# Constant and loops of the first layer's dense node stage (two interleaved chains of block groups)

A Trainium2 kernel in raw Bass, reviewed for correctness before it was run.

## The reference

~~~python
import numpy as np
import jax
import jax.numpy as jnp
def _softmax(x, axis=-1):
    return jax.nn.softmax(x, axis=axis)
def _gelu(x):
    return jax.nn.gelu(x, approximate=True)
def _silu(x):
    return jax.nn.silu(x)
def _sigmoid(x):
    return jax.nn.sigmoid(x)
def _layernorm(x, axis=-1, eps=1e-05):
    m = jnp.mean(x, axis=axis, keepdims=True)
    v = jnp.var(x, axis=axis, keepdims=True)
    return (x - m) / jnp.sqrt(v + eps)
def _scatter_add(tgt, idx, src, axis=0):
    return tgt.at[idx].add(src)
def _segment_sum(src, seg, n):
    return jax.ops.segment_sum(src, seg, n)
kernel_name = 'mk_gnn_resnorm_d2_gnn_r8_04b5eb'
def setup_inputs(seed: int=0):
    np.random.seed(seed)
    _w = jnp.asarray
    def _rec_inputs():
        import jax
        import jax.numpy as jnp
        _gk = jax.random.key(seed)
        x = -0.0009044 + 1 * jax.random.normal(jax.random.fold_in(_gk, 1), (12500, 16), jnp.float32)
        _s = jax.random.randint(jax.random.fold_in(_gk, 2), (200000,), 0, 12500, jnp.int32)
        _d = jax.random.randint(jax.random.fold_in(_gk, 3), (200000,), 0, 12500, jnp.int32)
        _loop = jnp.arange(12500, dtype=jnp.int32)
        src = jnp.concatenate([_s, _d, _loop])
        dst = jnp.concatenate([_d, _s, _loop])
        _o = jnp.argsort(dst, stable=True)
        src = src[_o]
        dst = dst[_o]
        return (x, src, dst)
    x, src, dst = _rec_inputs()
    def _L0_gnn_setup():
        import jax, jax.numpy as jnp
        import numpy as np
        N_NODES = 12500
        N_EDGES = 200000
        def _sage_conv(x, edge_index, W_l, b, W_r, num_nodes):
            src, dst = (edge_index[0], edge_index[1])
            msg_sum = jax.ops.segment_sum(x[src], dst, num_segments=num_nodes)
            deg = jax.ops.segment_sum(jnp.ones((edge_index.shape[1],), x.dtype), dst, num_segments=num_nodes)
            agg = msg_sum / jnp.maximum(deg, 1.0)[:, None]
            return agg @ W_l + b + x @ W_r
        key = jax.random.key(seed)
        ks = jax.random.split(key, 8)
        x = jax.random.normal(ks[0], (N_NODES, 16), dtype=jnp.float32)
        edge_index = jax.random.randint(ks[1], (2, N_EDGES), 0, N_NODES, dtype=jnp.int64)
        s1 = 1.0 / np.sqrt(16.0)
        s2 = 1.0 / np.sqrt(32.0)
        W1_l = jax.random.normal(ks[2], (16, 32), dtype=jnp.float32) * s1
        b1 = jax.random.normal(ks[3], (32,), dtype=jnp.float32) * s1
        W1_r = jax.random.normal(ks[4], (16, 32), dtype=jnp.float32) * s1
        W2_l = jax.random.normal(ks[5], (32, 16), dtype=jnp.float32) * s2
        b2 = jax.random.normal(ks[6], (16,), dtype=jnp.float32) * s2
        W2_r = jax.random.normal(ks[7], (32, 16), dtype=jnp.float32) * s2
        return {'x': x, 'edge_index': edge_index, 'W1_l': W1_l, 'b1': b1, 'W1_r': W1_r, 'W2_l': W2_l, 'b2': b2, 'W2_r': W2_r}
    _L0_gnn_all = _L0_gnn_setup()
    _L0_gnn_in = {k: v for k, v in _L0_gnn_all.items() if k in ('W1_l', 'b1', 'W1_r', 'W2_l', 'b2', 'W2_r')}
    del _L0_gnn_all
    def _L1_gnn_setup():
        import jax, jax.numpy as jnp
        import numpy as np
        STALK_DIM = 16
        N_NODES = 6250
        N_EDGES = 50000
        HIDDEN = 64
        key = jax.random.key(seed)
        k1, k2, k3, k4 = jax.random.split(key, 4)
        d = STALK_DIM
        x = jax.random.normal(k1, (N_NODES, d), dtype=jnp.float32)
        edge_index = jax.random.randint(k2, (2, N_EDGES), 0, N_NODES, dtype=jnp.int64)
        W1 = jax.random.normal(k3, (HIDDEN, 2 * d), dtype=jnp.float32) * (1.0 / np.sqrt(2 * d))
        b1 = jnp.zeros((HIDDEN,), dtype=jnp.float32)
        W2 = jax.random.normal(k4, (d, HIDDEN), dtype=jnp.float32) * (1.0 / np.sqrt(HIDDEN))
        b2 = jnp.zeros((d,), dtype=jnp.float32)
        return {'x': x, 'edge_index': edge_index, 'W1': W1, 'b1': b1, 'W2': W2, 'b2': b2}
    _L1_gnn_all = _L1_gnn_setup()
    _L1_gnn_in = {k: v for k, v in _L1_gnn_all.items() if k in ('W1', 'b1', 'W2', 'b2')}
    del _L1_gnn_all
    return {'x': x, 'src': src, 'dst': dst, 'L0_gnn_W1_l': _L0_gnn_in['W1_l'], 'L0_gnn_b1': _L0_gnn_in['b1'], 'L0_gnn_W1_r': _L0_gnn_in['W1_r'], 'L0_gnn_W2_l': _L0_gnn_in['W2_l'], 'L0_gnn_b2': _L0_gnn_in['b2'], 'L0_gnn_W2_r': _L0_gnn_in['W2_r'], 'L1_gnn_W1': _L1_gnn_in['W1'], 'L1_gnn_b1': _L1_gnn_in['b1'], 'L1_gnn_W2': _L1_gnn_in['W2'], 'L1_gnn_b2': _L1_gnn_in['b2']}
def reference(x, src, dst, L0_gnn_W1_l, L0_gnn_b1, L0_gnn_W1_r, L0_gnn_W2_l, L0_gnn_b2, L0_gnn_W2_r, L1_gnn_W1, L1_gnn_b1, L1_gnn_W2, L1_gnn_b2):
    import jax
    import jax.numpy as jnp
    def _L0_gnn_ref(x, edge_index, W1_l, b1, W1_r, W2_l, b2, W2_r):
        import jax, jax.numpy as jnp
        import numpy as np
        N_NODES = 12500
        N_EDGES = 200000
        def _sage_conv(x, edge_index, W_l, b, W_r, num_nodes):
            src, dst = (edge_index[0], edge_index[1])
            msg_sum = jax.ops.segment_sum(x[src], dst, num_segments=num_nodes)
            deg = jax.ops.segment_sum(jnp.ones((edge_index.shape[1],), x.dtype), dst, num_segments=num_nodes)
            agg = msg_sum / jnp.maximum(deg, 1.0)[:, None]
            return agg @ W_l + b + x @ W_r
        n = x.shape[0]
        h = _sage_conv(x, edge_index, W1_l, b1, W1_r, n)
        h = jax.nn.relu(h)
        out = _sage_conv(h, edge_index, W2_l, b2, W2_r, n)
        return out
    def _L1_gnn_ref(x, edge_index, W1, b1, W2, b2):
        import jax, jax.numpy as jnp
        import numpy as np
        STALK_DIM = 16
        N_NODES = 6250
        N_EDGES = 50000
        HIDDEN = 64
        d = x.shape[1]
        n = x.shape[0]
        src, dst = (edge_index[0], edge_index[1])
        xs, xd = (x[src], x[dst])
        def reflection(a, b):
            h = jax.nn.relu(jnp.concatenate([a, b], axis=1) @ W1.T + b1)
            return h @ W2.T + b2
        def householder(v):
            vn = v / jnp.maximum(jnp.linalg.norm(v, axis=1, keepdims=True), 1e-12)
            return jnp.eye(d, dtype=v.dtype)[None] - 2.0 * vn[:, :, None] * vn[:, None, :]
        F_s = householder(reflection(xs, xd))
        F_d = householder(reflection(xd, xs))
        L_sd = -jnp.einsum('eki,ekj->eij', F_s, F_d)
        ones_e = jnp.ones(src.shape[0], dtype=x.dtype)
        deg = jnp.zeros(n, dtype=x.dtype).at[src].add(ones_e).at[dst].add(ones_e)
        deg_inv_sqrt = 1.0 / jnp.sqrt(jnp.maximum(deg, 1e-05))
        coef = deg_inv_sqrt[src] * deg_inv_sqrt[dst]
        msg_s = coef[:, None] * jnp.einsum('eij,ej->ei', L_sd, xd)
        msg_d = coef[:, None] * jnp.einsum('eji,ej->ei', L_sd, xs)
        out = x - jnp.zeros_like(x).at[src].add(msg_s) - jnp.zeros_like(x).at[dst].add(msg_d)
        return jax.nn.relu(out)
    edge_index = jnp.stack([src, dst])
    x = _layernorm(x + _L0_gnn_ref(x, edge_index, L0_gnn_W1_l, L0_gnn_b1, L0_gnn_W1_r, L0_gnn_W2_l, L0_gnn_b2, L0_gnn_W2_r), axis=-1)
    x = _layernorm(x + _L1_gnn_ref(x, edge_index, L1_gnn_W1, L1_gnn_b1, L1_gnn_W2, L1_gnn_b2), axis=-1)
    return x
_drawn_inputs = setup_inputs
def setup_inputs(seed=0):
    import zlib
    import numpy as np
    out = dict(_drawn_inputs(seed))
    spreads = {'L1_gnn_b1': (0.0, 0.8), 'L1_gnn_b2': (0.0, 0.658)}
    factors = {}
    for name, (base, spread) in spreads.items():
        noise = np.random.default_rng([zlib.crc32(name.encode()), seed]).standard_normal(out[name].shape)
        drawn = base * np.exp(spread * noise) if base else spread * noise
        out[name] = jnp.asarray(drawn.astype(out[name].dtype))
    for name, factor in factors.items():
        out[name] = (out[name] * factor).astype(out[name].dtype)
    return out
~~~

## The kernel before

This version passed the check below.

Parts that the change does not touch are left out, as marked.

~~~python
import concourse.bass as bass
from concourse import mybir
from contextlib import ExitStack
fp32 = mybir.dt.float32
bf16 = mybir.dt.bfloat16
i32 = mybir.dt.int32
ALU = mybir.AluOpType
ACT = mybir.ActivationFunctionType
AX = mybir.AxisListType.X
def up(n, m):
    return -(-n // m) * m
P = 128
F = 16
NODES = 12500
EDGES = 412500
BLOCKS = -(-NODES // P)
PAD_NODE = BLOCKS * P - 1
GROUP = 4
LANES = 2
GROUPS = up(-(-BLOCKS // GROUP), LANES)
NBP = GROUPS * GROUP
HID1, HID2 = 32, 64
CH = 8
PAIR = 2 * CH
QUAD = 4 * CH
NT0 = up(-(-EDGES // P), PAIR)
NT1 = up((EDGES + BLOCKS * (P - 1)) // P, QUAD)
NTL = NT1 + QUAD
NT2 = up((NT1 * P + BLOCKS * (P - 1)) // P, QUAD)
NTB = up(max(NTL, NT2), P)
HB = NT1 // QUAD
assert BLOCKS <= HB <= P
ROW = F + 1
PARTS = 3
MROW = (PARTS * F + 2) // 2
NO_LANE = 255
ROWS = -(-NTL // P)
assert NTL * P >= NT0 * P + BLOCKS * (P - 1) and ROWS * (3 * P + P // 2) <= CH * BLOCKS * F
BANK = 512
FILLS = 8
LN_EPS = 1e-5
NORM_EPS2 = 1e-24
class Chain:
    def __init__(self, eng, sem):
        self.eng, self.sem, self.n, self.base = eng, sem, 0, None
    def __call__(self, ins):
        ins.then_inc(self.sem, 1)
        self.n += 1
        self.eng.wait_ge(self.sem, self.n if self.base is None else self.base + self.n)
    def on(self, eng):
        self.eng = eng
        return self
    def turn(self, i, per_turn):
        self.base, self.n = i * per_turn, 0
def gnn(nc, x, src, dst, W1l, b1, W1r, W2l, b2, W2r, V1, c1, V2, c2, out):
    ctx = ExitStack()
    sems = {}
    def sem(name):
        sems[name] = ctx.enter_context(nc.semaphore(name))
        return sems[name]
    def sbuf(stack, name, shape, dt=fp32):
        return stack.enter_context(nc.sbuf_tensor(name, shape, dt))
    def banks(stack, name, n=1):
        return stack.enter_context(nc.psum_tensor(name, [P, n, BANK], fp32))
    def view(bank, n, m):
        return bank[:, 0:n * m].rearrange("p (n m) -> p n m", n=n)
    x_table = nc.dram_tensor("x_table", [BLOCKS * P, F], fp32).ap()
    h_table = nc.dram_tensor("h_table", [BLOCKS * P, F], fp32).ap()
    y_table = nc.dram_tensor("y_table", [BLOCKS * P, ROW], fp32).ap()
    given_list = nc.dram_tensor("given_list", [NT0 + 2, P], i32).ap()
    slot_list = nc.dram_tensor("slot_list", [P * NTL, 1], i32).ap()
    messages = nc.dram_tensor("messages", [P * NT2, MROW], fp32).ap()
    tile_block_dram = [nc.dram_tensor(f"tile_block_dram{n}", [NTB], i32).ap() for n in range(2)]
    with ctx:
        lane_row = sbuf(ctx, "lane_row", [P, P])
        part = sbuf(ctx, "part", [P, 1])
        ident = sbuf(ctx, "ident", [P, P])
        ident_b = sbuf(ctx, "ident_b", [P, P], bf16)
        ones_b = sbuf(ctx, "ones_b", [P, 1], bf16)
        before = sbuf(ctx, "before", [P, P])
        ones = sbuf(ctx, "ones", [P, P])
        zeros = sbuf(ctx, "zeros", [P, BANK])
        x_nodes = sbuf(ctx, "x_nodes", [P, NBP, F])
        h_nodes = sbuf(ctx, "h_nodes", [P, NBP, 2 * F])
        y_nodes = sbuf(ctx, "y_nodes", [P, NBP, ROW])
        y_parts = sbuf(ctx, "y_parts", [P, BLOCKS, PARTS, ROW], bf16)
        r_deg = sbuf(ctx, "r_deg", [P, BLOCKS])
        deg_sum = sbuf(ctx, "deg_sum", [P, BLOCKS])
        deg_dst = sbuf(ctx, "deg_dst", [P, BLOCKS])
        acc = sbuf(ctx, "acc", [P, CH, BLOCKS, F])
        hist = sbuf(ctx, "hist", [P, HB])
        first = sbuf(ctx, "first", [P, HB])
        tiles = sbuf(ctx, "tiles", [P, HB])
        ends = sbuf(ctx, "ends", [P, HB])
        total = sbuf(ctx, "total", [P, HB])
        tile_block = sbuf(ctx, "tile_block", [1, NTB], i32)
        tile_block2 = sbuf(ctx, "tile_block2", [1, NTB], i32)
        src_node = sbuf(ctx, "src_node", [P, NTL], i32)
        src_lane = sbuf(ctx, "src_lane", [P, NTL], bf16)
        src_block = sbuf(ctx, "src_block", [P, NTL], bf16)
        dst_lane = sbuf(ctx, "dst_lane", [P, NTL], bf16)
        address = sbuf(ctx, "address", [P, NT1], i32)
        shift = sbuf(ctx, "shift", [P, P])
        order_flag = sbuf(ctx, "order_flag", [P, 1], i32)
        w1 = sbuf(ctx, "w1", [P, GROUP, HID1])
        w2 = sbuf(ctx, "w2", [HID1, 2 * F])
        b1c = sbuf(ctx, "b1c", [HID1, 1])
        b2r = sbuf(ctx, "b2r", [P, F])
        v1 = sbuf(ctx, "v1", [P, GROUP, P])
        v1c = sbuf(ctx, "v1c", [P, 1])
        v2 = sbuf(ctx, "v2", [P, 2 * F])
        v2r = sbuf(ctx, "v2r", [P, 2 * F])
        s_vec = sem("s_vec")
        vec_chain = Chain(None, s_vec)
        s_const, s_fill, s_load, s_w = sem("s_const"), sem("s_fill"), sem("s_load"), sem("s_w")
# ... lines 116 to 120 left out
        with nc.Block() as block:
# ... lines 122 to 170 left out
            def _(act):
                act.wait_ge(s_fill, 1)
                v1t = V1.rearrange("h k -> k h")
                loads = [(w2[:, 0:F], W2l), (w2[:, F:2 * F], W2r), (b1c[:, :], b1.rearrange("(h o) -> h o", o=1)),
# ... lines 175 to 179 left out
                         (v2r[:, 0:F], c2.partition_broadcast(P)), (v2r[:, F:2 * F], c2.partition_broadcast(P))]
                for g in range(GROUP):
                    r = 2 * F * g
                    loads += [(w1[r:r + F, g, :], W1l), (w1[r + F:r + 2 * F, g, :], W1r),
# ... lines 184 to 195 left out
        class Rank:
# ... lines 197 to 202 left out
            def count_block(self, dve, h):
                dve.wait_ge(self.s_hist, h + 1)
                nc.vector.tensor_scalar(mask[:, 0:self.n], self.block_of, lane_row[:, bass.ds(h, 1)], 0.0,
                                        ALU.is_equal, ALU.add, accum_out=hist[:, bass.ds(h, 1)]
                                        ).then_inc(self.s_hist, 1)
            def slots_of_block(self, h):
                self.steps.turn(h, 3)
                n = self.n
                return (
                    lambda dve: self.steps.on(dve)(nc.vector.tensor_scalar(
                        mask[:, 0:n], self.block_of, lane_row[:, bass.ds(h, 1)], None, ALU.is_equal)),
                    lambda dve: self.steps.on(dve)(nc.vector.tensor_tensor_scan(
                        count[:, 0:n], mask[:, 0:n], mask[:, 0:n], first[:, bass.ds(h, 1)], ALU.add, ALU.max)),
                    lambda dve: (dve.sem_inc(self.s_rtick), self.steps.on(dve)(nc.vector.copy_predicated(
                        slot[:, 0:n], mask[:, 0:n].bitcast(mybir.dt.int16), count[:, 0:n]))),
                )
            def place_blocks(self, counted):
# ... lines 220 to 225 left out
                tbi = sbuf(own, f"tbi{self.tag}", [P, NTB // P], i32)
                both = view(banks(own, f"both{self.tag}")[:, 0, :], 2, HB)
                with nc.Block() as block:
                    @block.gpsimd
# ... lines 230 to 284 left out
        own = ExitStack()
        next_ps = banks(own, "next_ps")
        some_ps = banks(own, "some_ps")
        first_block = sbuf(own, "first_block", [P, 1])
        viol = sbuf(own, "viol", [P, 2])
# ... lines 290 to 352 left out
        pay_v = sbuf(order, "pay_v", [P, 2, CH], i32)
        flat_ps = banks(order, "flat_ps", -(-ROWS * P // BANK))[:, :, :].rearrange("p a l -> p (a l)")
        line = acc_flat[:, 0:ROWS * 2 * P].rearrange("p (g l) -> p g l", l=2 * P)
        RUN = ROWS * 2 * P
# ... lines 357 to 420 left out
        with nc.Block() as block:
# ... lines 422 to 439 left out
            def _(act):
                def payload(at, b):
                    nc.scalar.copy(pay_i[:, b, :], address[:, bass.ds(at + b * CH, CH)])
                    nc.scalar.copy(pay_v[:, b, :], src_node[:, bass.ds(at + b * CH, CH)]).then_inc(s_pay, 1)
                flag = flag_of(act)
                with act.If(flag == 1):
# ... lines 446 to 456 left out
            def _(pool):
# ... lines 458 to 460 left out
                with pool.If(flag == 1):
                    pool.wait_ge(s_rows, 1)
                    for g in range(ROWS):
                        for half, row in ((0, row0), (1, row1)):
                            pool.indirect_dma_start(
                                out=row_pairs[:, g, half * P:(half + 1) * P], out_offset=None, in_=given_list,
                                in_offset=bass.IndirectOffsetOnAxis(ap=row[:, g:g + 1], axis=0)).then_inc(s_got, 16)
                with pool.Else():
                    with pool.Fori(0, NT0 // PAIR) as i:
                        for b in range(2):
                            pool.wait_ge(s_pay, i * 2 + (b + 1))
                            pool.sem_inc(s_ptick)
                            for k in range(CH):
                                pool.indirect_dma_start(
                                    out=slot_list,
                                    out_offset=bass.IndirectOffsetOnAxis(ap=pay_i[:, b, k:k + 1], axis=0),
                                    in_=pay_v[:, b, k:k + 1], in_offset=None).then_inc(s_put[b], 16)
                    for b in range(2):
# ... lines 479 to 511 left out
        def blocks_of(table, tiles_from, engine, n=CH):
            return nc.values_load_multi_w_load_instructions(
                table[0:1, bass.ds(tiles_from, n)], engines=[engine], min_val=0, max_val=BLOCKS - 1,
                skip_runtime_bounds_check_because="the table of tiles' blocks is clamped to the last block")[1]
        def aggregate(tag, table, with_degrees):
# ... lines 517 to 521 left out
            hot = sbuf(own, f"hot{tag}", [P, 2, CH, P])
            sum_banks = banks(own, f"sum_banks{tag}", 4)
            sum_ps = sum_banks[:, :, :].rearrange("p a (b f) -> p (a b) f", f=F)
            if with_degrees:
                hot_dl = sbuf(own, f"hot_dl{tag}", [P, 2, CH, P], bf16)
                hot_sl = sbuf(own, f"hot_sl{tag}", [P, 2, CH, P], bf16)
                hot_sb = sbuf(own, f"hot_sb{tag}", [P, 2, CH, P], bf16)
                deg_ps = banks(own, f"deg_ps{tag}", 2)
            turns = NT1 // PAIR
            with nc.Block() as block:
                @block.scalar
                def _(act):
                    for b in range(2):
                        nc.scalar.copy(idx[:, b, :], src_node[:, b * CH:(b + 1) * CH]).then_inc(s_idx, 1)
                    with act.Fori(0, turns) as i:
                        for b in range(2):
                            act.wait_ge(s_row[b], i * (16 * CH) + 16 * CH)
                            act.sem_inc(s_tick)
                            nc.scalar.copy(idx[:, b, :], src_node[:, bass.ds(i * PAIR + (PAIR + b * CH), CH)]
                                           ).then_inc(s_idx, 1)
                @block.gpsimd
                def _(pool):
                    def gather(b):
                        for k in range(CH):
                            pool.indirect_dma_start(
                                out=rows[:, b, k, :], out_offset=None, in_=table,
                                in_offset=bass.IndirectOffsetOnAxis(ap=idx[:, b, k:k + 1], axis=0)
                            ).then_inc(s_row[b], 16)
                    for b in range(2):
                        pool.wait_ge(s_idx, b + 1)
                        gather(b)
                    with pool.Fori(0, turns) as i:
                        for b in range(2):
                            pool.wait_ge(s_idx, i * 2 + (b + 3))
                            pool.wait_ge(s_mm, i * 2 + (b + 3))
                            pool.sem_inc(s_tick)
                            gather(b)
                    for b in range(2):
                        pool.wait_ge(s_row[b], (turns + 1) * 16 * CH)
                @block.vector
                def _(dve):
                    if with_degrees:
                        dve.sem_inc(by_src.s_hist)
                    with dve.Fori(0, NT1 // QUAD) as i:
                        ranking = () if with_degrees else by_src.slots_of_block(i)
                        for q in range(4):
                            b = q % 2
                            at = bass.ds(i * QUAD + q * CH, CH)
                            dve.wait_ge(s_mm, i * 4 + (q + 1))
                            last = one_hot(hot[:, b, :, :], dst_lane[:, at], CH)
                            if with_degrees:
                                one_hot(hot_dl[:, b, :, :], dst_lane[:, at], CH)
                                one_hot(hot_sl[:, b, :, :], src_lane[:, at], CH)
                                last = one_hot(hot_sb[:, b, :, :], src_block[:, at], CH)
                            last.then_inc(s_hot, 1)
                            if with_degrees and q == 0:
                                by_src.count_block(dve, i)
                            if q < len(ranking):
                                ranking[q](dve)
                    chain = vec_chain.on(dve)
                    dve.wait_ge(s_mm, 2 * turns + 2)
                    chain(nc.vector.tensor_copy(sums, sum_ps[:, 0:BLOCKS, :]))
                    if with_degrees:
                        chain(nc.vector.tensor_copy(deg_dst[:, :], deg_ps[:, 0, 0:BLOCKS]))
                        chain(nc.vector.tensor_tensor(deg_sum[:, :], deg_dst[:, :], deg_ps[:, 1, 0:BLOCKS], ALU.add))
                    else:
                        by_src.addresses(chain)
                @block.tensor
                def _(pe):
                    pe.sem_inc(s_mm, 2)
                    for n in range(4):
                        nc.tensor.matmul(sum_banks[:, n, :], zeros[:, 0:P], zeros[:, 0:BANK], start=True, stop=True)
                    if with_degrees:
                        for n in range(2):
                            nc.tensor.matmul(deg_ps[:, n, 0:P], zeros[:, 0:P], zeros[:, 0:P], start=True, stop=True)
                    with pe.Fori(0, turns) as i:
                        for b in range(2):
                            at = blocks_of(tile_block, i * PAIR + b * CH, mybir.EngineType.PE)
                            pe.wait_ge(s_row[b], i * (16 * CH) + 16 * CH)
                            pe.wait_ge(s_hot, i * 2 + (b + 1))
                            pe.sem_inc(s_tick)
                            if with_degrees:
                                for k in range(CH):
                                    nc.tensor.matmul(deg_ps[:, 1, 0:P], hot_sl[:, b, k, :], hot_sb[:, b, k, :],
                                                     start=False, stop=True, skip_group_check=True)
                                for k in range(CH):
                                    nc.tensor.matmul(deg_ps[:, 0, bass.ds(at[k], 1)], hot_dl[:, b, k, :], ones_b[:, :],
                                                     start=False, stop=True, skip_group_check=True)
                            for k in range(CH):
                                to = sum_ps[:, bass.ds(at[k], 1), :].rearrange("p a f -> p (a f)")
                                last = nc.tensor.matmul(to, hot[:, b, k, :], rows[:, b, k, :], start=False, stop=True,
                                                        skip_group_check=True)
                            last.then_inc(s_mm, 1)
            own.close()
        aggregate("a", x_table, True)
        by_src.place_blocks(HB + 1)
        s_cat, s_nt, s_ht = sem("s_cat"), sem("s_nt"), sem("s_ht")
        s_node = [sem(f"s_node{j}") for j in range(LANES)]
        s_node_go = [sem(f"s_node_go{j}") for j in range(LANES)]
        own = ExitStack()
        cat = sbuf(own, "cat", [P, NBP, 2 * F])
        stage = sbuf(own, "stage", [P, LANES, P])
        stage_t = sbuf(own, "stage_t", [P, LANES, P])
        hidden = sbuf(own, "hidden", [HID1, LANES, GROUP * P])
        stage_ps = banks(own, "stage_ps", LANES)[:, :, 0:P]
        hidden_ps = banks(own, "hidden_ps", LANES)[0:HID1, :, :]
        out_banks = banks(own, "out_banks", LANES)
        STEPS = 7
        turns_n = GROUPS // LANES
        with nc.Block() as block:
            @block.vector
            def _(dve):
                chain = vec_chain.on(dve)
                nc.vector.tensor_scalar(r_deg[:, :], deg_dst[:, :], 1.0, None, ALU.max)
                chain(nc.vector.memset(cat[:, BLOCKS:, 0:F], 0.0))
                nc.vector.tensor_copy(cat[:, :, F:2 * F], x_nodes[:, :, :])
                chain(nc.vector.reciprocal(r_deg[:, :], r_deg[:, :]))
                chain(nc.vector.tensor_tensor(cat[:, 0:BLOCKS, 0:F], sums,
                                              r_deg[:, :].unsqueeze(2).to_broadcast([P, BLOCKS, F]), ALU.mult))
                dve.sem_inc(s_cat)
                with dve.Fori(0, turns_n) as g:
                    for j in range(LANES):
                        dve.wait_ge(s_node[j], g * STEPS + 6)
                        dve.sem_inc(s_nt)
                        nc.vector.tensor_copy(h_nodes[:, bass.ds(g * (LANES * GROUP) + j * GROUP, GROUP), :],
                                              view(out_banks[:, j, :], GROUP, 2 * F)).then_inc(s_node[j], 1)
                for j in range(LANES):
                    dve.wait_ge(s_node[j], turns_n * STEPS)
            @block.scalar
            def _(act):
                act.wait_ge(s_cat, 1)
                with act.Fori(0, turns_n) as g:
                    for j in range(LANES):
                        act.wait_ge(s_node_go[j], g + 1)
                        act.sem_inc(s_nt)
                        nc.scalar.copy(stage[:, j, :], cat[:, bass.ds(g * (LANES * GROUP) + j * GROUP, GROUP), :]
                                       .rearrange("p b f -> p (b f)")).then_inc(s_node[j], 1)
                    for j in range(LANES):
                        act.wait_ge(s_node[j], g * STEPS + 2)
                        act.sem_inc(s_nt)
                        nc.scalar.copy(stage_t[:, j, :], stage_ps[:, j, :]).then_inc(s_node[j], 1)
                    for j in range(LANES):
                        act.wait_ge(s_node[j], g * STEPS + 4)
                        act.sem_inc(s_nt)
                        nc.scalar.activation(hidden[:, j, :], hidden_ps[:, j, :], ACT.Relu, bias=b1c[:, 0:1]
                                             ).then_inc(s_node[j], 1)
            @block.tensor
            def _(pe):
                for j in range(LANES):
                    pe.sem_inc(s_node_go[j])
                with pe.Fori(0, turns_n) as g:
                    for j in range(LANES):
                        pe.wait_ge(s_node[j], g * STEPS + 1)
                        pe.sem_inc(s_nt)
                        nc.tensor.transpose(stage_ps[:, j, :], stage[:, j, :], ident[:, :]).then_inc(s_node[j], 1)
                    for j in range(LANES):
                        pe.wait_ge(s_node[j], g * STEPS + 3)
                        pe.sem_inc(s_nt)
                        for k in range(GROUP):
                            last = nc.tensor.matmul(hidden_ps[:, j, k * P:(k + 1) * P], w1[:, k, :], stage_t[:, j, :],
                                                    start=True, stop=True)
                        last.then_inc(s_node[j], 1)
                    for j in range(LANES):
                        pe.wait_ge(s_node[j], g * STEPS + 5)
                        pe.sem_inc(s_nt)
                        for k in range(GROUP):
                            last = nc.tensor.matmul(view(out_banks[:, j, :], GROUP, 2 * F)[:, k, :],
                                                    hidden[:, j, k * P:(k + 1) * P], w2[:, :], start=True, stop=True)
                        last.then_inc(s_node[j], 1)
                    for j in range(LANES):
                        pe.wait_ge(s_node[j], g * STEPS + 7)
                        pe.sem_inc(s_node_go[j])
            @block.sync
            def _(sp):
                for j in range(LANES):
                    sp.wait_ge(s_node[j], turns_n * STEPS)
                sp.dma_start(h_table.rearrange("(b l) f -> l b f", l=P), h_nodes[:, 0:BLOCKS, 0:F]).then_inc(s_ht, 16)
                sp.wait_ge(s_ht, 16)
        own.close()
        aggregate("b", h_table, False)
        own = ExitStack()
        t_sum = sbuf(own, "t_sum", [P, BLOCKS, F])
        t_sq = sbuf(own, "t_sq", [P, BLOCKS, F])
        t_mean = sbuf(own, "t_mean", [P, BLOCKS])
        t_var = sbuf(own, "t_var", [P, BLOCKS])
        t_deg = sbuf(own, "t_deg", [P, BLOCKS])
        rest = sbuf(own, "rest", [P, BLOCKS, ROW])
        s_sq, s_rt = sem("s_sq"), sem("s_rt")
        def wide(v):
            return v[:, :].unsqueeze(2).to_broadcast([P, BLOCKS, F])
        def layer_norm(dve, chain, to, turn):
            chain(nc.vector.tensor_reduce(t_mean[:, :], t_sum[:, :, :], AX, ALU.add))
            chain(nc.vector.tensor_scalar(t_mean[:, :], t_mean[:, :], 1.0 / F, None, ALU.mult))
            chain(nc.vector.tensor_tensor(t_sum[:, :, :], t_sum[:, :, :], wide(t_mean), ALU.subtract))
            chain(nc.vector.tensor_tensor(t_sq[:, :, :], t_sum[:, :, :], t_sum[:, :, :], ALU.mult))
            chain(nc.vector.tensor_reduce(t_var[:, :], t_sq[:, :, :], AX, ALU.add))
            chain(nc.vector.tensor_scalar(t_var[:, :], t_var[:, :], 1.0 / F, LN_EPS, ALU.mult, ALU.add))
            dve.sem_inc(s_sq)
            dve.wait_ge(s_rt, turn)
            chain(nc.vector.reciprocal(t_var[:, :], t_var[:, :]))
            chain(nc.vector.tensor_tensor(to, t_sum[:, :, :], wide(t_var), ALU.mult))
        s_y = sem("s_y")
        with nc.Block() as block:
            @block.vector
            def _(dve):
                chain = vec_chain.on(dve)
                chain(nc.vector.tensor_scalar(t_deg[:, :], deg_sum[:, :], 1e-5, None, ALU.max))
                chain(nc.vector.tensor_tensor(t_sum[:, :, :], sums, wide(r_deg), ALU.mult))
                chain(nc.vector.tensor_tensor(t_sum[:, :, :], t_sum[:, :, :], h_nodes[:, 0:BLOCKS, F:2 * F], ALU.add))
                chain(nc.vector.tensor_tensor(t_sum[:, :, :], t_sum[:, :, :],
                                              b2r[:, :].unsqueeze(1).to_broadcast([P, BLOCKS, F]), ALU.add))
                chain(nc.vector.tensor_tensor(t_sum[:, :, :], t_sum[:, :, :], x_nodes[:, 0:BLOCKS, :], ALU.add))
                layer_norm(dve, chain, y_nodes[:, 0:BLOCKS, 0:F], 2)
                chain(nc.vector.reciprocal(y_nodes[:, 0:BLOCKS, F], t_deg[:, :]))
                chain(nc.vector.tensor_copy(y_parts[:, :, 0, :], y_nodes[:, 0:BLOCKS, :]))
                chain(nc.vector.tensor_tensor(rest[:, :, :], y_nodes[:, 0:BLOCKS, :], y_parts[:, :, 0, :], ALU.subtract))
                chain(nc.vector.tensor_copy(y_parts[:, :, 1, :], rest[:, :, :]))
                chain(nc.vector.tensor_tensor(y_parts[:, :, 2, :], rest[:, :, :], y_parts[:, :, 1, :], ALU.subtract))
                dve.sem_inc(s_y)
            @block.scalar
            def _(act):
                act.wait_ge(s_sq, 1)
                nc.scalar.sqrt(t_deg[:, :], t_deg[:, :]).then_inc(s_rt, 1)
                nc.scalar.sqrt(t_var[:, :], t_var[:, :]).then_inc(s_rt, 1)
            @block.sync
            def _(sp):
                sp.wait_ge(s_y, 1)
                sp.dma_start(y_table.rearrange("(b l) f -> l b f", l=P), y_nodes[:, 0:BLOCKS, :]).then_inc(s_y, 16)
                sp.wait_ge(s_y, 17)
        own.close()
        s_idx, s_adr, s_msg = sem("s_idx3"), sem("s_adr3"), sem("s_msg3")
        s_row = [sem(f"s_row3{q}") for q in range(4)]
        s_put = [sem(f"s_put3{b}") for b in range(2)]
        s_hot, s_hott, s_hotc, s_ownr = sem("s_hot3"), sem("s_hott"), sem("s_hotc"), sem("s_own3")
        s_xc, s_xt, s_xtc, s_hid, s_hidr, s_map = (sem(n) for n in ("s_xc", "s_xt", "s_xtc", "s_hid", "s_hidr", "s_map"))
        s_free = sem("s_free")
        s_msg2 = sem("s_msg2")
        s_mapu, s_mm, s_add, s_tick, s_d = (sem(n) for n in ("s_mapu", "s_mm3", "s_add3", "s_tick3", "s_d3"))
        own = ExitStack()
        idx = sbuf(own, "idx3", [P, 4, CH], i32)
        adr = sbuf(own, "adr3", [P, 2, CH], i32)
        rows = sbuf(own, "rows3", [P, 4, CH, ROW])
        hot = sbuf(own, "hot3", [P, 2, CH, P], bf16)
        hot_t = sbuf(own, "hot_t", [P, CH, P], bf16)
        xx = sbuf(own, "xx", [P, 2, CH, 2, F])
        inv = sbuf(own, "inv", [P, 2, CH, 2])
        xx_t = sbuf(own, "xx_t", [P, 2, P])
        hid = sbuf(own, "hid", [P, CH, P])
        v = sbuf(own, "v", [P, CH, 2, F])
        t = sbuf(own, "t", [P, CH, 2, F])
        t2 = sbuf(own, "t2", [P, CH, 2, F])
        w = sbuf(own, "w", [P, CH, 2, F])
        n2 = sbuf(own, "n2", [P, CH, 2])
        d = sbuf(own, "d", [P, CH, 2])
        msg = sbuf(own, "msg", [P, 2, CH, 2, MROW])
        msg_b = msg[:, :, :, :, :].rearrange("p b k e m -> p (b k e m)").bitcast(bf16).rearrange(
            "p (b k e m) -> p b k e m", b=2, k=CH, e=2)
        hot_ps = banks(own, "hot_ps")[:, 0, :].bitcast(bf16).rearrange("p (k l) -> p k l", l=P)
        own_ps = view(banks(own, "own_ps")[:, 0, :], CH, ROW)
        xx_ps = view(banks(own, "xx_ps")[:, 0, :], 2, P)
        hid_ps = banks(own, "hid_ps", 2)[:, :, :].rearrange("p a (k l) -> p (a k) l", l=P)
        map_ps = view(banks(own, "map_ps")[:, 0, :], CH, 2 * F)
        sum_ps = view(banks(own, "sum_ps3")[:, 0, :], CH, F)
        turns = NT1 // QUAD
        DSTEPS = 18
        with nc.Block() as block:
            @block.gpsimd
            def _(pool):
                def gather(q):
                    for k in range(CH):
                        pool.indirect_dma_start(
                            out=rows[:, q, k, :], out_offset=None, in_=y_table,
                            in_offset=bass.IndirectOffsetOnAxis(ap=idx[:, q, k:k + 1], axis=0)
                        ).then_inc(s_row[q], 16)
                pool.sem_inc(s_free, 2)
# ... lines 797 to 799 left out
                with pool.Fori(0, turns) as i:
                    for q in range(4):
# ... lines 802 to 810 left out
                        for k in range(CH):
                            pool.indirect_dma_start(
                                out=messages, out_offset=bass.IndirectOffsetOnAxis(ap=adr[:, b, k:k + 1], axis=0),
                                in_=msg[:, b, k, 0, :], in_offset=None).then_inc(s_put[b], 16)
                        gather((q + 3) % 4)
# ... lines 816 to 820 left out
            def _(act):
                def copy_hot(c):
                    act.wait_ge(s_hott, c + 1)
                    act.sem_inc(s_tick)
                    nc.scalar.copy(hot_t[:, :, :], hot_ps).then_inc(s_hotc, 1)
                for q in range(3):
                    nc.scalar.copy(idx[:, q, :], src_node[:, q * CH:(q + 1) * CH]).then_inc(s_idx, 1)
                def ends(c, q, row_count, idx_from, used):
                    b = q % 2
# ... lines 830 to 834 left out
                    act.sem_inc(s_tick)
                    nc.scalar.copy(xx[:, b, :, 0, :], rows[:, q, :, 0:F])
                    nc.scalar.copy(xx[:, b, :, 1, :], own_ps[:, :, 0:F])
                    nc.scalar.copy(inv[:, b, :, 1], rows[:, q, :, F])
                    nc.scalar.copy(inv[:, b, :, 0], own_ps[:, :, F]).then_inc(s_xc, 1)
                    nc.scalar.copy(idx[:, (q + 3) % 4, :], src_node[:, bass.ds(idx_from, CH)]).then_inc(s_idx, 1)
                    act.wait_ge(s_xt, c + 1)
                    act.sem_inc(s_tick)
                    nc.scalar.copy(xx_t[:, :, :], xx_ps[:, :, :]).then_inc(s_xtc, 1)
                    act.wait_ge(s_hid, c + 1)
                    act.sem_inc(s_tick)
# ... lines 846 to 851 left out
                with act.Fori(0, turns) as i:
                    for q in range(4):
                        b, c = q % 2, i * 4 + q
                        act.wait_ge(s_free, c + 1)
                        act.sem_inc(s_tick)
                        nc.scalar.copy(msg_b[:, b, :, 0, PARTS * F], src_lane[:, bass.ds(i * QUAD + q * CH, CH)])
                        nc.scalar.copy(adr[:, b, :], address[:, bass.ds(i * QUAD + q * CH, CH)]).then_inc(s_adr, 1)
                        ends(c + 1, (q + 1) % 4, i * (16 * CH) + 16 * CH * ((q + 1) // 4 + 1),
                             i * QUAD + (q + 4) * CH, c + 1)
            @block.tensor
            def _(pe):
                def own_rows(c, b, at):
# ... lines 864 to 871 left out
                    for k in range(CH):
                        for j in range(PARTS):
                            last = nc.tensor.matmul(
                                own_ps[:, k, :], hot_t[:, k, :],
                                y_parts[:, bass.ds(blocks[k], 1), j, :].rearrange("p a f -> p (a f)"),
                                start=(j == 0), stop=(j == PARTS - 1))
                    last.then_inc(s_ownr, 1)
                def hiddens(c, b):
# ... lines 880 to 888 left out
                    for k in range(CH):
                        last = nc.tensor.matmul(hid_ps[:, k, :], v1[:, k % GROUP, :], xx_t[:, k // GROUP, :],
                                                start=True, stop=True)
                    last.then_inc(s_hid, 1)
# ... lines 893 to 918 left out
            def _(dve):
# ... lines 920 to 928 left out
                with dve.Fori(0, turns) as i:
                    steps.turn(i, 4 * DSTEPS)
                    for q in range(4):
# ... lines 932 to 965 left out
                        for k in range(CH):
                            to = acc[:, k, bass.ds(at[k], 1), 0:F].rearrange("p a f -> p (a f)")
                            last = nc.vector.tensor_tensor(to, to, sum_ps[:, k, :], ALU.add)
                        last.then_inc(s_add, 1)
                        one_hot(hot[:, b, :, :], dst_lane[:, bass.ds(i * QUAD + (q + 2) * CH, CH)], CH
                                ).then_inc(s_hot, 1)
                chain = vec_chain.on(dve)
# ... lines 973 to 978 left out
        DEEP = 4
# ... lines 980 to 984 left out
        hot = sbuf(own, "hot4", [P, DEEP, CH, P], bf16)
        sum_banks = banks(own, "sum_banks4", 4)
        sum_ps = sum_banks[:, :, :].rearrange("p a (b f) -> p (a b) f", f=F)
        m_rows = messages.rearrange("(p t) w -> p t w", p=P)
        turns4 = NT2 // (DEEP * CH)
        with nc.Block() as block:
            @block.sync
            def _(sp):
                with sp.Fori(0, turns4) as i:
                    for q in range(DEEP):
                        sp.wait_ge(s_mm, i * DEEP + (q + 1))
                        sp.sem_inc(s_tick)
                        sp.dma_start(got[:, q, :, :], m_rows[:, bass.ds(i * (DEEP * CH) + q * CH, CH), :]
                                     ).then_inc(s_in[q], 16)
            @block.vector
# ... lines 1000 to 1009 left out
            def _(pe):
# ... lines 1011 to 1013 left out
                with pe.Fori(0, turns4) as i:
                    turn_at = blocks_of(tile_block2, i * (DEEP * CH), mybir.EngineType.PE, DEEP * CH)
                    for q in range(DEEP):
# ... lines 1017 to 1020 left out
                        for k in range(CH):
                            to = sum_ps[:, bass.ds(at[k], 1), :].rearrange("p a f -> p (a f)")
                            for j in range(PARTS):
                                last = nc.tensor.matmul(to, hot[:, q, k, :], got_b[:, q, k, j * F:(j + 1) * F],
# ... lines 1025 to 1058 left out
_INS = ['x', 'src', 'dst', 'L0_gnn_W1_l', 'L0_gnn_b1', 'L0_gnn_W1_r', 'L0_gnn_W2_l', 'L0_gnn_b2', 'L0_gnn_W2_r',
        'L1_gnn_W1', 'L1_gnn_b1', 'L1_gnn_W2', 'L1_gnn_b2']
_OUTS = [((NODES, F), 'float32')]
def kernel(**inputs):
# ... lines 1063 to 1068 left out
    for name in _INS:
        a = _np.ascontiguousarray(inputs[name])
        arrays[f"in_{name}_dram"] = a
        args.append(nc.dram_tensor(f"in_{name}_dram", a.shape, _mybir.dt.from_np(a.dtype), kind="ExternalInput").ap())
    for i, (shape, dtype) in enumerate(_OUTS):
        dt = _mybir.dt.from_np(_np.dtype(dtype))
        args.append(nc.dram_tensor(f"out_{i}_dram", shape, dt, kind="ExternalOutput").ap())
# ... lines 1076 to 1080 left out
~~~

## The change

The dense part of the first graph layer runs over groups of four node blocks, two groups in flight at a time, each with its own staging buffers, PSUM banks and semaphores. The constant that sets how many groups are in flight is now called `TRACKS`. Elsewhere in this kernel "lane" means a node's position within its block of 128, as in `lane_row`, `src_lane` and `NO_LANE`, so the new name keeps the two ideas apart. The value stays 2, and all shapes, trip counts and waits are meant to be as before.

~~~diff
--- before.py
+++ after.py
@@ -15,10 +15,10 @@
 EDGES = 412500
 BLOCKS = -(-NODES // P)
 PAD_NODE = BLOCKS * P - 1
 GROUP = 4
-LANES = 2
-GROUPS = up(-(-BLOCKS // GROUP), LANES)
+TRACKS = 2
+GROUPS = up(-(-BLOCKS // GROUP), TRACKS)
 NBP = GROUPS * GROUP
 HID1, HID2 = 32, 64
 CH = 8
 PAIR = 2 * CH
@@ -615,20 +615,20 @@
             own.close()
         aggregate("a", x_table, True)
         by_src.place_blocks(HB + 1)
         s_cat, s_nt, s_ht = sem("s_cat"), sem("s_nt"), sem("s_ht")
-        s_node = [sem(f"s_node{j}") for j in range(LANES)]
-        s_node_go = [sem(f"s_node_go{j}") for j in range(LANES)]
+        s_node = [sem(f"s_node{j}") for j in range(TRACKS)]
+        s_node_go = [sem(f"s_node_go{j}") for j in range(TRACKS)]
         own = ExitStack()
         cat = sbuf(own, "cat", [P, NBP, 2 * F])
-        stage = sbuf(own, "stage", [P, LANES, P])
-        stage_t = sbuf(own, "stage_t", [P, LANES, P])
-        hidden = sbuf(own, "hidden", [HID1, LANES, GROUP * P])
-        stage_ps = banks(own, "stage_ps", LANES)[:, :, 0:P]
-        hidden_ps = banks(own, "hidden_ps", LANES)[0:HID1, :, :]
-        out_banks = banks(own, "out_banks", LANES)
+        stage = sbuf(own, "stage", [P, TRACKS, P])
+        stage_t = sbuf(own, "stage_t", [P, TRACKS, P])
+        hidden = sbuf(own, "hidden", [HID1, TRACKS, GROUP * P])
+        stage_ps = banks(own, "stage_ps", TRACKS)[:, :, 0:P]
+        hidden_ps = banks(own, "hidden_ps", TRACKS)[0:HID1, :, :]
+        out_banks = banks(own, "out_banks", TRACKS)
         STEPS = 7
-        turns_n = GROUPS // LANES
+        turns_n = GROUPS // TRACKS
         with nc.Block() as block:
             @block.vector
             def _(dve):
                 chain = vec_chain.on(dve)
@@ -639,62 +639,62 @@
                 chain(nc.vector.tensor_tensor(cat[:, 0:BLOCKS, 0:F], sums,
                                               r_deg[:, :].unsqueeze(2).to_broadcast([P, BLOCKS, F]), ALU.mult))
                 dve.sem_inc(s_cat)
                 with dve.Fori(0, turns_n) as g:
-                    for j in range(LANES):
+                    for j in range(TRACKS):
                         dve.wait_ge(s_node[j], g * STEPS + 6)
                         dve.sem_inc(s_nt)
-                        nc.vector.tensor_copy(h_nodes[:, bass.ds(g * (LANES * GROUP) + j * GROUP, GROUP), :],
+                        nc.vector.tensor_copy(h_nodes[:, bass.ds(g * (TRACKS * GROUP) + j * GROUP, GROUP), :],
                                               view(out_banks[:, j, :], GROUP, 2 * F)).then_inc(s_node[j], 1)
-                for j in range(LANES):
+                for j in range(TRACKS):
                     dve.wait_ge(s_node[j], turns_n * STEPS)
             @block.scalar
             def _(act):
                 act.wait_ge(s_cat, 1)
                 with act.Fori(0, turns_n) as g:
-                    for j in range(LANES):
+                    for j in range(TRACKS):
                         act.wait_ge(s_node_go[j], g + 1)
                         act.sem_inc(s_nt)
-                        nc.scalar.copy(stage[:, j, :], cat[:, bass.ds(g * (LANES * GROUP) + j * GROUP, GROUP), :]
+                        nc.scalar.copy(stage[:, j, :], cat[:, bass.ds(g * (TRACKS * GROUP) + j * GROUP, GROUP), :]
                                        .rearrange("p b f -> p (b f)")).then_inc(s_node[j], 1)
-                    for j in range(LANES):
+                    for j in range(TRACKS):
                         act.wait_ge(s_node[j], g * STEPS + 2)
                         act.sem_inc(s_nt)
                         nc.scalar.copy(stage_t[:, j, :], stage_ps[:, j, :]).then_inc(s_node[j], 1)
-                    for j in range(LANES):
+                    for j in range(TRACKS):
                         act.wait_ge(s_node[j], g * STEPS + 4)
                         act.sem_inc(s_nt)
                         nc.scalar.activation(hidden[:, j, :], hidden_ps[:, j, :], ACT.Relu, bias=b1c[:, 0:1]
                                              ).then_inc(s_node[j], 1)
             @block.tensor
             def _(pe):
-                for j in range(LANES):
+                for j in range(TRACKS):
                     pe.sem_inc(s_node_go[j])
                 with pe.Fori(0, turns_n) as g:
-                    for j in range(LANES):
+                    for j in range(TRACKS):
                         pe.wait_ge(s_node[j], g * STEPS + 1)
                         pe.sem_inc(s_nt)
                         nc.tensor.transpose(stage_ps[:, j, :], stage[:, j, :], ident[:, :]).then_inc(s_node[j], 1)
-                    for j in range(LANES):
+                    for j in range(TRACKS):
                         pe.wait_ge(s_node[j], g * STEPS + 3)
                         pe.sem_inc(s_nt)
                         for k in range(GROUP):
                             last = nc.tensor.matmul(hidden_ps[:, j, k * P:(k + 1) * P], w1[:, k, :], stage_t[:, j, :],
                                                     start=True, stop=True)
                         last.then_inc(s_node[j], 1)
-                    for j in range(LANES):
+                    for j in range(TRACKS):
                         pe.wait_ge(s_node[j], g * STEPS + 5)
                         pe.sem_inc(s_nt)
                         for k in range(GROUP):
                             last = nc.tensor.matmul(view(out_banks[:, j, :], GROUP, 2 * F)[:, k, :],
                                                     hidden[:, j, k * P:(k + 1) * P], w2[:, :], start=True, stop=True)
                         last.then_inc(s_node[j], 1)
-                    for j in range(LANES):
+                    for j in range(TRACKS):
                         pe.wait_ge(s_node[j], g * STEPS + 7)
                         pe.sem_inc(s_node_go[j])
             @block.sync
             def _(sp):
-                for j in range(LANES):
+                for j in range(TRACKS):
                     sp.wait_ge(s_node[j], turns_n * STEPS)
                 sp.dma_start(h_table.rearrange("(b l) f -> l b f", l=P), h_nodes[:, 0:BLOCKS, 0:F]).then_inc(s_ht, 16)
                 sp.wait_ge(s_ht, 16)
         own.close()
~~~

## The check

The check is the build for the chip, then a run in the instruction-level simulator with its race detector on. The run must end, and the outputs must be finite and agree with the reference within bounds. The ways it can end:

A. it passes
B. a data race: two accesses to the same memory (SBUF, PSUM or DRAM) that nothing orders, a PSUM bank conflict among them
C. a semaphore race: a wait that different increments can meet, or an increment or clear that is not ordered with a wait and can change what the wait sees
D. deadlock or hang: instructions wait on each other for ever, whether the build finds the cycle, the simulator stops, or the run times out
E. NaN or inf turns up in an output or on the way
F. wrong values: finite, but they differ from the reference by more than the check allows
G. a read of memory that was never written or still holds another tile's data, or an access out of bounds
H. the build refuses the kernel: no space, an operand or instruction that the hardware rules do not allow, or a check of the builder such as low-precision accumulation
I. the chip stops the program with an error

## The review, before the run

The diff replaces `LANES = 2` by `TRACKS = 2` and substitutes the name in the group count, the node-stage allocations and the five engine programs. The risks are a missed or clashing name, or an expression that changed during substitution.

**Names.** Every `LANES` visible in the old text lies in the three hunks: the constant, `GROUPS`, the two semaphore lists, six allocations, `turns_n`, two `bass.ds` offsets and the `range` loops of vector, scalar, tensor and sync. A leftover in an unshown line would raise a NameError at build time. The shown code outside the node stage sizes things by constants such as `NBP`, `BLOCKS`, `GROUP` and `CH`, and a later stage has its own constant `DEEP`. No shown line binds `TRACKS` otherwise. `NO_LANE` and `lane_row` are rightly untouched.

**Derived numbers.** `BLOCKS` = 98, ceil(98/4) = 25, rounded up to a multiple of 2 gives `GROUPS` = 26. `NBP` = 104 and `turns_n` = 13, all as before. The last slice starts at 12·8 + 4 = 100 and ends at 104, so `cat` and `h_nodes` stay in bounds.

**s_node[j], per trip of 7.**
- The scalar engine waits on `s_node_go[j]` for g+1 and its stage copy raises the count to 7g+1.
- The transpose waits for 7g+1 and makes 7g+2; the `stage_t` copy waits for that and makes 7g+3.
- The `w1` matmuls wait for 7g+3 and the last of four makes 7g+4; Relu waits for that and makes 7g+5.
- The `w2` matmuls wait for 7g+5 and make 7g+6; the vector copy waits `g * STEPS + 6` and makes 7g+7.
- The tensor engine waits `g * STEPS + 7` and only then runs `pe.sem_inc(s_node_go[j])`.

Each track is therefore one serial chain with one possible incrementer per value. The end value is 13·7 = 91, matching `turns_n * STEPS` on vector and sync.

**Deadlock.** Each go semaphore starts with one increment, so trip 0 proceeds. Within each phase, every engine visits track 0 before track 1. Vector waits only for 7g+6, and the tensor engine's wait for 7g+7 comes after it has issued both tracks' last matmuls. There is no cycle.

**Reuse while in flight.** `stage`, `stage_t`, `hidden` and the PSUM banks of track j are rewritten only after the go for the next trip, which follows the vector copy. That closes every read of the previous trip.

**PSUM.** `stage_ps`, `hidden_ps` and `out_banks` take 2 banks each, 6 of 8. A `hidden_ps` track is 4·128 = 512 fp32, exactly one bank; an `out_banks` track uses 128 columns. The tracks never share a bank and each track is one serial chain, so the bank-collision rule in the Trainium skill's "PSUM — Partial Sum Buffer" page is respected. All these matmuls use `start=True, stop=True` on disjoint columns, so no open partial sum is cleared.

**Initialisation.** `cat[:, BLOCKS:, 0:F]` is zeroed, columns `F:2 * F` come from all of `x_nodes`, and the remaining part is written before `dve.sem_inc(s_cat)`. The memset and the `x_nodes` copy precede later chained vector work, exactly as in the version that passed.

**Output.** Sync stores `h_nodes[:, 0:BLOCKS, 0:F]` after both tracks reach 91 and waits for `s_ht` 16 before the next aggregation gathers `h_table`.

**Numerics and build.** No dtype, operand, tensor name, semaphore name or allocation order changes, so the emitted program should be the same. Space, races and values then carry over from the old version.

The place that deserves the least trust is the set of unshown lines, where a leftover `LANES` could hide. That is unlikely, since the constant serves only this stage.

Chances: A 97%, B 0.5%, C 0.3%, D 0.3%, E 0.1%, F 0.3%, G 0.2%, H 1.2%, I 0.1%.

Forecast: A.

## The result

The version passed the check.

## Why

The change replaces one name for the constant 2 with another, and every expression that used it keeps its form. The version before the change passed the same check, so the question is whether anything besides the name moved.

**The name itself.** `TRACKS = 2` stands where `LANES = 2` stood, and `GROUPS`, the semaphore lists, the allocations and the vector, scalar, tensor and sync programs all use it. A use of the old name left on a line that runs while the program is built would raise a NameError. The pass shows that no such line exists.

**The shapes.** `BLOCKS` is 98, so `up(-(-BLOCKS // GROUP), TRACKS)` rounds 25 up to 26. `NBP` stays 104 and `turns_n = GROUPS // TRACKS` stays 13. The last slice of `bass.ds(g * (TRACKS * GROUP) + j * GROUP, GROUP)` covers blocks 100 to 103 of 104.
- Without the rounding there would be 25 groups and 12 turns, which cover 96 blocks. The store of `h_nodes[:, 0:BLOCKS, 0:F]` would then read two blocks that this stage had not written (not run).

**The step semaphores.** On track j each turn makes seven increments of `s_node[j]`: the stage copy, the transpose, the `stage_t` copy, the last `w1` matmul, the Relu, the last `w2` matmul and the vector copy. The stage copy waits on `s_node_go[j]`; each of the other six waits for the count that the one before it makes. The final count is 13·7 = 91, which is the `turns_n * STEPS` that vector and sync wait for.
- Had the loop of one of these seven steps covered only one track, the other track's count would have stopped. With vector serving only track 0, track 1 would stand at 6. The tensor engine's `pe.wait_ge(s_node[j], g * STEPS + 7)` for j = 1, later in its turn than the matmuls that made the 6, would wait for ever (not run).

**The gate between turns.** The tensor engine raises `s_node_go[j]` only after `g * STEPS + 7`, that is, after the vector copy has left `out_banks`. The scalar engine's stage copy waits with `act.wait_ge(s_node_go[j], g + 1)`. No increment of the next turn can therefore be taken for one of this turn, and no buffer of the track is rewritten while it is read.
- With `g * STEPS + 6` there, the next stage copy and the vector copy could each make the count 7g+7 (not run).

**PSUM.** `stage_ps`, `hidden_ps` and `out_banks` take `TRACKS` banks each, six of eight. The tracks use separate banks. Each matmul and its reader are ordered by the step semaphore.
- A value of 3 would ask for nine banks, more than there are (not run).

**The output.** Sync stores `h_table` after both tracks reach 91 and waits for `s_ht` before `aggregate("b", h_table, False)`.

What the evidence does not settle: the pass does not compare the two built programs. That they are the same instruction for instruction follows from reading the diff. None of the slips above was tried.

## On a chip

No chip run is shown. By the code, the change adds no new chip risk, because the diff alters no instruction, operand, wait or allocation. Whatever the earlier version left open on a chip, such as real engine and DMA timing, stays open here.

## The review in hindsight

The forecast was right, though the review's opening counts five engine programs where the diff touches four. The deciding step stands under "Numerics and build": "No dtype, operand, tensor name, semaphore name or allocation order changes, so the emitted program should be the same." It rested on recomputed numbers (98, 26, 104, 13, 91), so an accidental change to one of the expressions behind them would have shown up.

It also named the likeliest way for such a change to fail, a use of the old name outside the hunks, and gave it the largest share of the remaining doubt. The pass closes that for every line that ran in the build.

The walk through `s_node` shows that the stage is sound by itself, which goes beyond what the rename needs. It did not say that `s_node_go[j]` ends at 14 while the last wait asks for 13. That spare increment is harmless, since no later wait in the printed code uses it.

## What to carry to other kernels

When a change renames a constant, check three things: the value is the same, every use moved, and the new name is bound nowhere else. Then recompute the numbers that derive from it: rounded counts, last slice, trip count, final semaphore value and banks. Also read each changed line for anything besides the name, since those numbers do not cover every expression. Agreement with a version that passed is a reason to expect the same ordering and numerics, not a proof of them. A forgotten use on a line run by the build stops the build if the old name is no longer bound anywhere.
